# A change to a kernel

A Trainium2 kernel in raw Bass. Each change is traced through the code before it is run; then its result is given, and at the end why.

## The inputs

From the reference program:

~~~python
kernel_name = 'mk_adaln_d2_jaxref_r8_daa2c0'
~~~

The reference program's inputs, by name, type and shape:

~~~text
L0_attn_hidden_states: float32 [8, 512, 256]
L0_attn_w_qkv: float32 [256, 384]
L0_attn_k_pos: float32 [8, 16, 8]
L0_attn_v_pos: float32 [8, 16, 8]
L0_attn_k_cw1: float32 [128, 128]
L0_attn_k_cb1: float32 [128]
L0_attn_k_cw2: float32 [128, 8]
L0_attn_k_cb2: float32 [8]
L0_attn_v_cw1: float32 [128, 128]
L0_attn_v_cb1: float32 [128]
L0_attn_v_cw2: float32 [128, 8]
L0_attn_v_cb2: float32 [8]
L0_attn_mem_ck: float32 [8, 1, 8]
L0_attn_mem_cv: float32 [8, 1, 8]
L0_attn_w_gate: float32 [256, 96]
L0_attn_b_gate: float32 [96]
L0_attn_w_out: float32 [256, 256]
L0_ffn_gate_weight: float32 [32, 128, 256]
L0_ffn_up_weight: float32 [32, 128, 256]
L0_ffn_down_weight: float32 [32, 256, 128]
L0_ffn_topk_idx: int32 [2048, 4]
L0_ffn_topk_weight: float32 [2048, 4]
L0_c: float32 [8, 256]
L0_wmod: float32 [256, 1536]
L1_attn_c_attn_w: float32 [256, 768]
L1_attn_c_attn_b: float32 [768]
L1_attn_c_proj_w: float32 [256, 256]
L1_attn_c_proj_b: float32 [256]
L1_attn_cam_gate: float32 [128]
L1_attn_cam_w0: float32 [1]
L1_attn_cam_w1: float32 [1]
L1_ffn_ln_w: float32 [256]
L1_ffn_ff_ln_w: float32 [256]
L1_ffn_wq: float32 [256, 2048]
L1_ffn_wk: float32 [256, 512]
L1_ffn_wv: float32 [256, 512]
L1_ffn_wo: float32 [2048, 256]
L1_ffn_wg: float32 [256, 16]
L1_ffn_w1: float32 [16, 256, 256]
L1_ffn_w3: float32 [16, 256, 256]
L1_ffn_w2: float32 [16, 256, 256]
L1_c: float32 [8, 256]
L1_wmod: float32 [256, 1536]
~~~

## The kernel

This version passes the check below. Parts that the changes do not touch are left out, as marked.

~~~python
import math
from contextlib import ExitStack
import numpy as np
import concourse.bass as bass
from concourse import mybir
F32 = mybir.dt.float32
BF16 = mybir.dt.bfloat16
U32 = mybir.dt.uint32
I32 = mybir.dt.int32
ALU = mybir.AluOpType
ACT = mybir.ActivationFunctionType
AX = mybir.AxisListType.X
NEG = -1e30
# ... lines 14 to 64 left out
def consts():
# ... lines 66 to 93 left out
    late = p[:, None] - q64[None]
    late = np.where((late >= 0) & (late <= 64), 0.0, NEG)
    early = np.where(p[:, None] <= q64[None], 0.0, NEG)
    c["smaskT"] = np.stack([np.concatenate([t, late], 1) for t in (early, late)], 1).astype(bf)
# ... lines 98 to 134 left out
def program(nc, D, out):
    with ExitStack() as top:
# ... lines 137 to 235 left out
        def phase_a(ctx, slots, owner):
# ... lines 237 to 342 left out
            N = 224
# ... lines 344 to 372 left out
            def steps(prepare, compressed, probe, shift, moved, score, times, fold, turn, project, close, after):
# ... lines 374 to 390 left out
                for s in range(quads[-1][0] + 5):
# ... lines 392 to 399 left out
                    while first < N and quads[first][0] == s:
# ... lines 401 to 930 left out
            def vector(e):
# ... lines 932 to 1207 left out
                def modulation(layer):
                    for c in range(3):
                        e.wait_ge(pe.sem, pe.at(("md", layer, c)))
                        for half, add, gate in (((0, 0.0, None), (1, 1.0, None)), ((0, 0.0, 0), (1, 0.0, None)),
                                                ((0, 1.0, None), (1, 0.0, 1)))[c]:
                            src = PS[0:8, c, 256 * half:256 * half + 256]
                            if gate is None:
                                e.tensor_scalar(md[:, layer, 2 * c + half, :], src, add, None, ALU.add
                                                ).then_inc(dve.sem, dve.mark(("md", layer, c)))
                            else:
                                e.tensor_copy(g4[:, 0, 2 * layer + gate, :], src
# ... lines 1219 to 1860 left out
                        chain(e, dve)
                        e.scalar_tensor_tensor(hm[:, u % 2, :], sg[:, u % 2, :], 0.5, p[:, 256:512], ALU.mult, ALU.mult
                                               ).then_inc(dve.sem, dve.mark(("hm", u)))
                    if t >= 2:
                        d = t - 2
                        if d >= 3:
                            e.wait_ge(c_o[d % 3].sem, c_o[d % 3].at(d - 3))
                        e.wait_ge(pe.sem, pe.at(("down", d)))
                        e.tensor_copy(ob[:, d % 3, :, :].rearrange("p a d -> p (a d)"), RD.of(("out", d))[:, :]
                                      ).then_inc(dve.sem, dve.mark(("out", d)))
                steps(front, main, tile, begin)
            return ((tensor, vector, scalar, pool, sync),
                    (pe, dve, act, c_in, c_i, c_w, c_out, c_f, c_fw, *c_x, *c_mc, *c_e, *c_g, *c_o, *c_y),
                    (RT, RU, RD, R))
        def phase_d(ctx, slots, owner, tally, ti, tt, first):
            def sb(n, shape, dt=F32):
                return sbt(ctx, "d_" + n, shape, dt)
            lnw, wk, wv, wq, y2, h, hT2, W = first
            rope = W[:, 7168:9216].rearrange("p (s w t) -> p s w t", s=2, w=2)
            cmask = sb("cmask", [128, 512], BF16)
            iota = sb("iota", [128, 16])
            below = sb("below", [128, 128], BF16)
            onesb = sb("onesb", [128, 128], BF16)
            tok = sb("tok", [128, 32], U32)
            wo = sb("wo", [128, 4, 4, 256])
            wg = sb("wg", [128, 2, 16])
            xb = sb("xb", [128, 4, 256])
            HT = sb("HT", [128, 2, 512])
            tr_ = W[:, 9216:11264].rearrange("p (s w t) -> p s w t", s=2, w=2)
            rr = W[:, 11264:12288].rearrange("p (s t) -> p s t", s=2)
            q = W[:, 12288:16384].rearrange("p (a c f t) -> p a c f t", a=2, c=2, f=2)
            kd = W[:, 16384:20480].rearrange("p (c g t) -> p c g t", c=2, g=4)
            vt = W[:, 20480:24576].rearrange("p (y j t) -> p y j t", y=2, j=4)
            ef = sb("ef", [128, 7, 2, 512])
            soft = sb("soft", [128, 3, 7, 2])
            nm, zz, zr = soft[:, 0], soft[:, 1], soft[:, 2]
            tf = sb("tf", [128, 12, 512])
            oT = sb("oT", [128, 2, 512])
            lg = sb("lg", [128, 4, 16])
            top = sb("top", [128, 4, 8])
            topi = sb("topi", [128, 4, 8], U32)
            topf = owner[:, 64:80].bitcast(F32).rearrange("p (i k) -> p i k", k=4)
            ge = owner[:, 80:96].bitcast(F32).rearrange("p (i k) -> p i k", k=4)
            pf = ge
            gz = sb("gz", [128, 2, 4])
            one = sb("one", [128, 4, 4, 16])
            hot = owner[:, 32:64].bitcast(BF16).rearrange("p (i e) -> p i e", e=16)
            rk = slots[:].bitcast(F32).rearrange("p (i e) -> p i e", e=16)
            pos = owner[:, 0:32].bitcast(U32).rearrange("p (s m) -> p s m", s=2)
            tab = wv[:, 0, 0:432].rearrange("p (a t) -> p a t", a=3)
            cnt = wv[:, 0, 432:512].rearrange("p (a e) -> p a e", a=5)
            lte = wv[:, 1, 0:256].rearrange("p (a e) -> p a e", a=16)
            spare = ef[:].rearrange("p a r t -> p (a r t)")
            tl = spare[:, 4608:5040].rearrange("p (a t) -> p a t", a=3)
            cmp = spare[:, 0:2304].rearrange("p (t e) -> p t e", e=16)
            many = spare[:, 0:512].rearrange("p (t e) -> p t e", e=32)
            hit = spare[:, 2304:4608].rearrange("p (t e) -> p t e", e=16)
            pe, dve, act, pool_ = sig("d_tensor"), sig("d_vector"), sig("d_scalar"), sig("d_pool")
            c_r, c_wo = sig("d_rope"), sig("d_wo")
            c_in, c_b, c_n, c_x, c_o = sig("d_inputs"), sig("d_table"), sig("d_new"), sig("d_x"), sig("d_out")
            c_mb = [sig(f"d_mod{i}") for i in range(2)]
            c_q = [sig(f"d_q{i}") for i in range(4)]
            c_k = [sig(f"d_k{i}") for i in range(2)]
            c_p = [sig(f"d_pairs{i}") for i in range(2)]
            S = Ring([PS[:, 0:2, :], PS[:, 2:4, :]])
            TX = Ring([PS[:, 4, :], PS[:, 5, :], PS[:, 6, :]])
            Y = PS[:, 7, 0:256]
            N = 64
            tiles = [(g, j) for g in range(4 * N) for j in range(g // 2 % 4 + 1)]
            place = {t: c for c, t in enumerate(tiles)}
            def unit(n):
                b, m = n // N, n % N
                return b, m // 16, m // 4 % 4, m // 2 % 2, m % 2
            def pair(g, part):
                nb = g // 2 % 4 + 1
                return tuple(range(2 * part, min(2 * part + 2, nb)))
            def halves(p, js):
                return p[:, 0:256 * len(js)].rearrange("p (k x q) -> p k x q", x=4, q=64)
            def spots(g, js, u):
                c = place[g, js[0]] % 12
# ... lines 1941 to 1947 stand in the diff
                                 for hh in range(2)]
                if b < 7:
                    projects += [(n + 44, ("k", b + 1, 0)), (n + 52, ("q", 4 * b + 4, 0)), (n + 56, ("q", 4 * b + 4, 1)),
                                 (n + 60 if b >= 0 else 1, ("v", b + 1, 0))]
            projects.sort()
            turned = [key for n, key in projects if key[0] != "v"]
            previous = dict(zip(turned[1:], turned))
# ... lines 1955 to 1962 stand in the diff
            def steps(before, after, project, scores, spread, turn, times, out_proj, collect):
                for m in sorted(ahead):
                    before(*ahead[m], 0)
                for n, key in projects:
                    if n < 0:
                        project(*key)
                for n in range(9 * N):
                    if n < 8 * N:
                        for n_, key in projects:
                            if n_ == n:
                                project(*key)
                        scores(n)
                    if n >= 6 and n % 2 == 0 and (n - 6) // 2 < 4 * N:
                        turn((n - 6) // 2, 1)
                    if n >= 5 and n % 2 and (n - 5) // 2 < 4 * N:
                        turn((n - 5) // 2, 0)
                    if n < 8 * N:
# ... lines 1980 to 1989 stand in the diff
                    if n < 7 * N and n % N in ahead:
                        before(*ahead[n % N], n // N + 1)
            def idle(*a):
                return iter(())
            def sync(e):
                def before(piece, k, b):
                    if piece != "x":
                        return
                    if b >= 2:
                        e.wait_ge(c_o.sem, c_o.at(("x", b - 2)))
                        e.wait_ge(dve.sem, dve.at(("lg", b - 2)))
                    if b == 0:
                        for t, n in ((cmask, "cmask1"), (wg, "wgr"), (below, "below")):
                            e.dma_start(t[:], D[n]).then_inc(c_in.sem, c_in.tick(16))
                        e.dma_start(iota[:], D["iota"][:, 0:16]).then_inc(c_in.sem, c_in.tick(16))
                        e.dma_start(tok[:], D["tok"]).then_inc(c_in.sem, c_in.mark("all", 16))
                        e.dma_start(wo[:], D["wo1"]).then_inc(c_wo.sem, c_wo.mark("wo", 16))
                        return
                    e.dma_start(xb[:], xout[:, 4 * b:4 * b + 4, :]).then_inc(c_x.sem, c_x.mark(("x", b), 16))
                    load_mod(e, c_mb[b % 2], b % 2, ("mod", b), 1, 1, b)
                def fill(experts):
                    for x in experts:
                        e.dma_start(W[:, 1536 * x:1536 * x + 1536], D["exp1"][x]).then_inc(filled[x], 16)
                def after(piece, k, b):
                    if piece == "square" and k == 3 and b == 7:
                        e.wait_ge(pe.sem, pe.at(("pv", 127)))
                        fill(range(8, 16))
                    elif piece == "x2":
                        if b < 7:
                            e.wait_ge(dve.sem, dve.at(("norm", b + 1)))
                        else:
                            e.wait_ge(c_o.sem, c_o.at(("x", b - 1)))
                        e.dma_start(xb[:], xout[:, 4 * b:4 * b + 4, :]).then_inc(c_x.sem, c_x.mark(("x2", b), 16))
                        if b == 7:
                            e.wait_ge(pe.sem, pe.at(("q", 31, 1, 1)))
                            e.wait_ge(c_q[3].sem, c_q[3].at(("q", 31, 1)))
                            fill(range(8))
                            e.wait_ge(pe.sem, pe.at(("v", 7, 1, 1)))
                            e.dma_start(tab, D["tiles"]).then_inc(c_b.sem, c_b.mark("table", 16))
                            e.dma_start(lte, D["lte"]).then_inc(c_b.sem, c_b.mark("table", 16))
                    elif piece == "lg":
                        e.wait_ge(dve.sem, dve.at(("xa", b)))
                        e.dma_start(xout[:, 4 * b:4 * b + 4, :], xb[:]).then_inc(c_o.sem, c_o.mark(("x", b), 16))
                def project(kind, a, c):
                    if kind == "v":
                        return
                    e.wait_ge(pool_.sem, pool_.at((kind, a, c)))
                    for g in range(4):
                        for s in range(2):
                            if kind == "q":
                                r, sem_ = 64 * (g % 2) + 32 * s, c_q[a % 2 * 2 + c]
                                e.dma_start(q[r:r + 32, a % 2, c, g // 2, :], rr[32 * g:32 * g + 32, s, :]
                                            ).then_inc(sem_.sem, sem_.mark((kind, a, c), 16))
                                continue
                            for r in (32 * s, 64 + 32 * s):
                                e.dma_start(kd[r:r + 32, c, g, :], rr[32 * g:32 * g + 32, s, :]
                                            ).then_inc(c_k[c].sem, c_k[c].mark((kind, a, c), 16))
                e.dma_start(rope[:], D["rope1"]).then_inc(c_r.sem, c_r.mark("rope", 16))
                steps(before, after, project, idle, idle, idle, idle, idle, idle)
            def tensor(e):
                def columns(name, src, ready, b):
                    e.wait_ge(dve.sem, dve.at(ready))
                    for k in range(2):
                        p, old = TX.take(act, (name, b, k))
                        vacate(e, old)
                        for i in range(4):
                            e.transpose(p[:, 128 * i:128 * i + 128], src[:, i, 128 * k:128 * k + 128], ident[:]
                                        ).then_inc(pe.sem, pe.mark((name, b, k)))
                    pe.mark((name, b), 0)
                def before(piece, k, b):
                    if piece == "hT" and b:
                        columns("hT", h, ("h", b), b)
                def after(piece, k, b):
                    if piece == "HT":
                        columns("HT", h, ("h2", b), b)
                    elif piece == "lg":
                        p, old = TX.take(dve, ("lg", b))
                        vacate(e, old)
                        e.wait_ge(act.sem, act.at(("HT", b)))
                        for i in range(4):
                            for k in range(2):
                                e.matmul(p[:, 16 * i:16 * i + 16], HT[:, k, 128 * i:128 * i + 128], wg[:, k, :],
# ... lines 2072 to 2151 left out
                def out_proj(J):
                    b, hp, i, _, _ = unit(4 * J)
                    if J:
                        e.wait_ge(dve.sem, dve.at(("y", J - 1)))
                    else:
                        e.wait_ge(c_in.sem, c_in.at("all"))
                        e.wait_ge(c_wo.sem, c_wo.at("wo"))
                    e.wait_ge(act.sem, act.at(("oT", J)))
                    for g in range(4):
                        for x in range(2):
                            at = 128 * g + 64 * x
                            e.matmul(Y[64 * x:64 * x + 64, :], oT[:, J % 2, at:at + 64], wo[:, hp, g, :],
                                     start=(g == 0), stop=(g == 3)).then_inc(pe.sem, pe.mark(("out", J)))
                steps(before, after, project, scores, idle, turn, times, out_proj, idle)
            def scalar(e):
# ... lines 2167 to 2179 left out
                def after(piece, k, b):
                    if piece == "h2root":
                        act_root(e, act, dve, b, "h2root", "h2var")
                    elif piece == "HT":
                        for k in range(2):
                            e.wait_ge(pe.sem, pe.at(("HT", b, k)))
                            e.activation(HT[:, k, :], TX.of(("HT", b, k)), ACT.Copy
                                         ).then_inc(act.sem, act.mark(("HT", b, k)))
                        act.mark(("HT", b), 0)
# ... lines 2189 to 2223 left out
            def vector(e):
# ... lines 2225 to 2246 left out
                def before(piece, k, b):
# ... lines 2248 to 2268 left out
                    elif piece == "h":
                        if k == 0:
                            if b >= 2:
                                e.wait_ge(pe.sem, pe.at(("HT", b - 2)))
                                e.wait_ge(c_p[b % 2].sem, c_p[b % 2].at(("row", b - 2)))
                        rms_rows("h", b, k, lnw[:, 0, :])
                def after(piece, k, b):
                    y = y2[:, b % 2, :, :]
                    if piece == "square":
# ... lines 2278 to 2280 left out
                    elif piece == "h2":
# ... lines 2282 to 2285 left out
                        rms_rows("h2", b, k, lnw[:, 1, :])
                    elif piece == "gate":
# ... lines 2288 to 2290 left out
                    elif piece == "xa":
                        e.wait_ge(c_x.sem, c_x.at(("x2", b)))
# ... lines 2293 to 2402 left out
                def scores(n):
# ... lines 2404 to 2415 left out
                    if n == 8 * N - 1:
# ... lines 2417 to 2429 left out
                def collect(J):
                    b, _, i, _, _ = unit(4 * J)
                    y = y2[:, b % 2, i, :]
                    e.wait_ge(pe.sem, pe.at(("out", J)))
                    chain(e, dve)
                    e.tensor_tensor(y, y, Y, ALU.add).then_inc(dve.sem, dve.mark(("y", J)))
                e.memset(onesb[:], 1.0).then_inc(dve.sem, dve.tick())
                steps(before, after, project, scores, idle, turn, idle, idle, collect)
            def pool(e):
# ... lines 2439 to 2460 left out
                def scores(n):
                    if n:
                        scale(n - 1)
                    if n == 8 * N - 1:
# ... lines 2465 to 2481 left out
        def phase_e(ctx, ti, tt, W):
# ... lines 2483 to 2627 left out
            def vector(e):
# ... lines 2629 to 2656 left out
                def gate(t):
# ... lines 2658 to 2679 left out
                for t in range(T + 1):
                    if t < T:
                        gate(t)
# ... lines 2683 to 2802 left out
~~~

## The check

Each version is built for the chip and then run in the instruction-level simulator with its race detector on. The run must end, and the outputs must be finite and agree with the reference within bounds. A version can fail by a data race, a semaphore race, a deadlock, NaN or inf, wrong values, a read of memory that it has not written, or a refusal by the build. The simulator fills memory that was never written with NaN and refuses most reads of bytes that still belong to an earlier tile.

## Change 1, to the kernel above

~~~diff
--- before.py
+++ after.py
@@ -1941,7 +1941,7 @@
                 return tf[:, c:c + len(js), :].rearrange("p k (x q) -> p k x q", x=4)[:, :, :, 64 * u:64 * u + 64]
             projects = []
             for b in range(-1, 8):
-                n = 64 * b + 1
+                n = 64 * b + 3
                 if b >= 0:
                     projects += [(n, ("v", b, 1)), (n + 12, ("k", b, 1))]
                     projects += [(n + 16 * hp + 4 + 4 * hh, ("q", 4 * b + hp + 1, hh)) for hp in range(3)
@@ -1955,8 +1955,8 @@
             ahead = {24: ("x", 0), 28: ("stats", 0), 29: ("stats", 1), 30: ("root", 0), 31: ("norm", 0),
                      32: ("norm", 1), 33: ("norm", 2), 34: ("norm", 3), 35: ("hstats", 0), 36: ("hstats", 1),
                      38: ("hroot", 0), 39: ("h", 0), 40: ("h", 1), 41: ("hT", 0)}
-            late = {-22: ("x2", 0), -1: ("square", 0), 3: ("square", 1), 7: ("square", 2), 11: ("square", 3),
-                    12: ("h2root", 0), 14: ("h2", 0), 15: ("h2", 1), 16: ("HT", 0), 17: ("gate", 0),
+            late = {-22: ("x2", 0), 0: ("square", 0), 4: ("square", 1), 8: ("square", 2), 12: ("square", 3),
+                    13: ("h2root", 0), 14: ("h2", 0), 15: ("h2", 1), 16: ("HT", 0), 17: ("gate", 0),
                     18: ("xa", 0), 19: ("lg", 0), 21: ("top", 0), 22: ("hot", 0), 23: ("ge", 0), 24: ("rank", 0),
                     26: ("gates", 0), 27: ("place", 0)}
             late.update((28 + j, ("meta", j)) for j in range(8))
@@ -1980,10 +1980,10 @@
                         spread(n)
                     if n >= 10 and n % 4 == 2 and (n - 10) // 4 < 2 * N:
                         times((n - 10) // 4)
-                    if n >= 12 and n % 4 == 0 and (n - 12) // 4 < 2 * N:
-                        out_proj((n - 12) // 4)
                     if n >= 14 and n % 4 == 2 and (n - 14) // 4 < 2 * N:
-                        collect((n - 14) // 4)
+                        out_proj((n - 14) // 4)
+                    if n >= 15 and n % 4 == 3 and (n - 15) // 4 < 2 * N:
+                        collect((n - 15) // 4)
                     for b in (n // N - 1, n // N):
                         if 0 <= b < 8 and n - 64 * (b + 1) in late:
                             after(*late[n - 64 * (b + 1)], b)
~~~

### Trace

1. Hunks in order.
 - Hunk 1: the base `n` in `projects` goes from 64b+1 to 64b+3, so every q/k/v projection is two steps later, except the fixed ("v", 0, 0) at 1. It touches TX banks, q, kd, vt, rr and the semaphores c_q, c_k, pool_.
 - Hunk 2: `late` moves "square" to 0, 4, 8, 12 and "h2root" to 13. "x2" stays at -22.
 - Hunk 3: `out_proj(J)` goes from 12+4J to 14+4J, and `collect(J)` from 14+4J to 15+4J. It touches PSUM bank 7 (`Y`), oT and y2.

2. Hunk 3, on bank 7. PE's `out_proj(J)` waits for `dve.at(("y", J - 1))`, and `collect(J-1)` now sits at step 11+4J, before 14+4J. For J=0 the pair is at 14 and 15, for J=64 at 270 and 271, for J=127 at 522 and 523, inside `range(9 * N)` = 576. The vector engine waits for `pe.at(("out", J))` before it reads `Y`. The bank alternates under two waits, so no conflict arises there.

3. Is the sum in y2 complete when "square" reads it? `unit(4 * J)` gives J = 16b+4hp+i, so the last head pass of row i is J = 16b+12+i. It is collected at 15+64b+48+4i = 64(b+1)-1+4i, which is offset -1, 3, 7, 11. The squares now run at 0, 4, 8, 12, each one step after its collect, and h2root at 13 follows the last. Hunk 2 agrees with hunk 3.

4. The oT slots: `oT[:, J % 2, ...]` is read by `out_proj(J)` at 14+4J, and `times(J+2)` is called at 18+4J, later in the step order. The scalar engine's oT write and its wait are in left-out lines.

5. Hunk 1, first trip, b=-1: n=-61. k(0,0) is at -17, q(0,0) at -9, q(0,1) at -5: all still below 0, so they run in the preamble in the same order. For b=0, v(0,1) is at 3, k(0,1) at 15, and the q projections at 7, 11, 23, 27, 39, 43.

6. Middle trip: the last q of batch b moves from 64b+41 to 64b+43, while `ahead` puts ("hT", 0) for b+1 at the end of step 64b+41. Formerly that projection preceded the transposition; now it follows it. Whether hT2 holds two batches is in left-out lines, so this cannot be settled from the text.

7. Last trip, b=7: n=451. With hp=2 and hh=1 the key is ("q", 4·7+3, 1) = ("q", 31, 1) at 451+32+4+4 = 491. Before the change it was 449+40 = 489. Which code depends on it? The sync engine, in `after` for "x2" with b == 7: `e.wait_ge(pe.sem, pe.at(("q", 31, 1, 1)))`, then `e.wait_ge(c_q[3].sem, c_q[3].at(("q", 31, 1)))`, then `fill(range(8))`.

8. When does that call occur? `late` has -22 for "x2", so it runs at 64·8-22 = 490: there 490//64 = 7, so the loop tries b in (6, 7), and for b=7, 490-512 = -22. It is called at the end of step 490.

9. Who increments c_q[3] to the awaited count? `sem_ = c_q[a % 2 * 2 + c]` with a=31, c=1 gives index 3, and the increments are `sem_.mark((kind, a, c), 16)` on the DMAs issued by `project` in the same `sync` function. That projection is in step 491. So the sync queue first reaches a wait for the full count of ("q", 31, 1), and the eight DMAs that would supply it come behind that wait in the same queue. Before the change they came at 489, ahead of it.

10. Could anything else raise c_q[3]? It is used in `project` only for odd a with c=1. Earlier uses, a=29 and below, give lower counts, and the mark for 31 adds 8·16 = 128 on top. No other printed line increments it. The Trainium skill says the semaphore wait of a DMA happens on the issuing sequencer before dispatch, so later DMAs cannot be issued past the blocked wait. The wait is never met.

11. The other sync wait touched, `pe.at(("pv", 127))` under square 3 at b=7, is at step 524; times(127) is at 518, so it is in order. It is never reached.

12. Weighing: the block of step 9 holds on every schedule, because one queue waits for its own later instructions. Without those DMAs the scores that need q(31,1) also stop. The hT2 question of step 6 is open and only possible. Forecast: the sync engine hangs at step 490 and the run ends in a deadlock.

Verdict before the run: it deadlocks (chance of passing: 3 in 100).

### Result

The version deadlocked.

~~~text
DeadlockException: Deadlock detected!
simulate(): machine quiescent with 31 timeline(s) still parked — deadlock:
  core 0 I-41385: parked on SemWait { wait: SyncWait { sync_type: semaphore, id: 199, ant_name: Some("d_q3"), wait_mode: sem_ge_imm, wait_value: Some(2048), wait_reg: None }, receive_overhead_ns: 29 }
  core 0 I-47299: parked on SemWait { wait: SyncWait { sync_type: semaphore, id: 183, ant_name: Some("d_tensor"), wait_mode: sem_ge_imm, wait_value: Some(8448), wait_reg: None }, receive_overhead_ns: 7 }
  core 0 I-51208: parked on SemWait { wait: SyncWait { sync_type: semaphore, id: 183, ant_name: Some("d_tensor"), wait_mode: sem_ge_imm, wait_value: Some(8463), wait_reg: None }, receive_overhead_ns: 8 }
  core 0 I-53081: parked on SemWait { wait: SyncWait { sync_type: semaphore, id: 184, ant_name: Some("d_vector"), wait_mode: sem_ge_imm, wait_value: Some(2701), wait_reg: None }, receive_overhead_ns: 35 }
[cut]
~~~

## Trying a fix

Step 9 found it: the park on d_q3 at 2048 is that wait, sixteen odd-a projections times 128. The listing is cut at 31 timelines. The repair must put "x2" behind step 491; -20 calls it at 492, keeping the projection shift.

~~~diff
--- before.py
+++ after.py
@@ -1956,5 +1956,5 @@
                      32: ("norm", 1), 33: ("norm", 2), 34: ("norm", 3), 35: ("hstats", 0), 36: ("hstats", 1),
                      38: ("hroot", 0), 39: ("h", 0), 40: ("h", 1), 41: ("hT", 0)}
-            late = {-22: ("x2", 0), 0: ("square", 0), 4: ("square", 1), 8: ("square", 2), 12: ("square", 3),
+            late = {-20: ("x2", 0), 0: ("square", 0), 4: ("square", 1), 8: ("square", 2), 12: ("square", 3),
                     13: ("h2root", 0), 14: ("h2", 0), 15: ("h2", 1), 16: ("HT", 0), 17: ("gate", 0),
                     18: ("xa", 0), 19: ("lg", 0), 21: ("top", 0), 22: ("hot", 0), 23: ("ge", 0), 24: ("rank", 0),
~~~

The sync queue now issues the eight DMAs of ("q", 31, 1) at 491 and waits for them at 492, the one-step gap that held before. For earlier b, "x2" still follows "norm" and precedes "xa". The hT2 order remains open, but the run reached the last batch without a report on it. A tail wait in left-out lines could still hide a second fault; a pass is likely. Chance of passing: 86 in 100.

The patched version passed the check.

The run confirms that the wait is met; the patched version was not run on a chip. The patch cures the fault and gives up two steps of lead for "x2" at every b. "must put "x2" behind step 491" is too strong: `project` opens a step and `after` comes later in the same step, so -21 would do. "the park on d_q3 at 2048 is that wait" is not shown: the message names no engine, and a wait of the scores for the same count may stand in left-out lines. Either way d_q3 had not reached 2048. "cut at 31 timelines" misreads the count of parked timelines.

## Why change 1 failed

A queue that waits for the full count of DMAs it issues itself has to reach those DMAs first. That comes from the code of `sync`; the Trainium skill's page "DMA: Bandwidth & Descriptors" adds that waits happen on the issuing sequencer before dispatch. Before the change the projection's step, 489, came ahead of the wait's, 490; the change moved it to 491. A chip would hang too (not run).

The trace in hindsight. The forecast was right, and by the real cause. Steps 7 to 10 decided it. The message agrees, though it does not name the engine of I-41385; if that is the sync queue's wait, the wait on `pe.at(("q", 31, 1, 1))` just before it had been passed. Step 4 left the oT write and step 6 the hT2 buffering open on left-out lines; the patched version keeps the new `out_proj` and `collect` steps and the later projections, so the check finds no fault in either, though that proves nothing for a chip. Step 3's match of the squares with the collects also stands in the patched version. Step 11's "The other sync wait touched" is too narrow: hunk 1 also moves the projection that the wait on `pe.at(("v", 7, 1, 1))` needs, from 449 to 451, still ahead of that wait.

To carry over. When a schedule moves one group of steps, check every wait placed in another group against the new step of its increment, at the last trip too, and above all where the waiting queue itself issues that increment.
